# A change to a kernel

A Trainium2 kernel in Tile for eight cores. Each change is traced through the code before it is run; then its result is given, and at the end why.

## The inputs

From the reference program:

~~~python
kernel_name = 'mk_seq_preln_d1_jaxref_r8_52768e'
~~~

The reference program's inputs, by name, type and shape, before any split over the cores:

~~~text
L0_attn_x: bfloat16 [2, 1024, 128]
L0_attn_Wq: bfloat16 [128, 128]
L0_attn_bq: bfloat16 [128]
L0_attn_Wk: bfloat16 [128, 128]
L0_attn_bk: bfloat16 [128]
L0_attn_Wv: bfloat16 [128, 128]
L0_attn_bv: bfloat16 [128]
L0_attn_Wp: bfloat16 [128, 128]
L0_attn_bp: bfloat16 [128]
L0_attn_rel_bias_table: bfloat16 [32, 16]
L0_ffn_Wr: bfloat16 [128, 8]
L0_ffn_norm_w: bfloat16 [8, 128]
L0_ffn_Wg: bfloat16 [8, 128, 256]
L0_ffn_Wu: bfloat16 [8, 128, 256]
L0_ffn_Wd: bfloat16 [8, 256, 128]
L0_ffn_f_norm: bfloat16 [128]
L0_ffn_fWg: bfloat16 [128, 64]
L0_ffn_fWu: bfloat16 [128, 64]
L0_ffn_fWd: bfloat16 [64, 128]
~~~

## The kernel

This version passes the check below.

~~~python
import math
import ml_dtypes
import numpy as np
import concourse.bass as bass
from concourse import mybir
from concourse.kernels.custom_comms.mesh import tile_mesh_einops_device
F32 = mybir.dt.float32
FR = mybir.dt.float32r
BF = mybir.dt.bfloat16
AF = mybir.ActivationFunctionType
OP = mybir.AluOpType
GROUPS = [list(range(8))]
SCALE = 1.0 / math.sqrt(8.0)
NEAR = 240
def input_shard_spec():
    cols = ("core_b", "hbm")
    return {
        "L0_attn_x": ("core_a", None, None),
        "L0_attn_Wq": (None, cols),
        "L0_attn_Wk": (None, cols),
        "L0_attn_Wv": (None, cols),
        "L0_attn_bq": (cols,),
        "L0_attn_bk": (cols,),
        "L0_attn_rel_bias_table": (None, cols),
    }
def _bucket(n):
    n = np.maximum(n, 0)
    ns = np.maximum(n, 1).astype(np.float32)
    big = 16 + (np.log(ns / np.float32(16)) / np.float32(math.log(8.0)) * np.float32(16)).astype(np.int32)
    return np.where(n < 16, n, np.minimum(big, 31))
def _constants():
    bf = ml_dtypes.bfloat16
    inv = (1.0 / 10000.0 ** (np.arange(0, 8, 2, dtype=np.float32) / np.float32(8))).astype(np.float32)
    fr = np.arange(1024, dtype=np.float32)[:, None] * inv[None, :]
    fr = np.concatenate([fr, fr], -1)
    cos = np.cos(fr.astype(np.float64)).astype(np.float32)
    sin = np.sin(fr.astype(np.float64)).astype(np.float32)
    sin[:, :4] *= -1
    cs = np.concatenate([cos, sin], 1).reshape(8, 128, 16).transpose(1, 0, 2).copy()
    eye = np.eye(128, dtype=np.float32)
    p = np.arange(128)
    lstrict = (p[:, None] < p[None]).astype(np.float32)
    b = p // 64
    a_lt = (b[:, None] < b[None]).astype(np.float32)
    a_le = (b[:, None] <= b[None]).astype(np.float32)
    smask = np.tril(np.ones((8, 8), np.float32), -1)
    d = np.arange(128 + NEAR) - 127
    oh = np.zeros((33, d.size), np.float32)
    for k, dd in enumerate(d):
        if dd < 0:
            oh[32, k] = 1
        else:
            oh[int(_bucket(np.array(dd))), k] = 1
    f0 = np.concatenate([np.zeros((128, 64), np.float32), eye * (p < 64)], 1)
    f1 = np.concatenate([eye * (p >= 64), np.zeros((128, 64), np.float32)], 1)
    c2 = np.concatenate([eye[::-1], lstrict, a_lt, a_le, f0, f1], 1).astype(bf)
    return cs, eye, eye.astype(bf), c2, smask, oh.astype(bf)
def kernel(tc, ins, outs):
    with tc.manual_schedule():
        _body(tc, ins, outs)
def _body(tc, ins, outs):
    nc = tc.nc
    cs_np, eye_np, c1_np, c2_np, smask_np, oh_np = _constants()
    c_cs = nc.inline_tensor(cs_np, name="c_cs")
    c_eye = nc.inline_tensor(eye_np, name="c_eye")
    c_1 = nc.inline_tensor(c1_np, name="c_1")
    c_2 = nc.inline_tensor(c2_np, name="c_2")
    c_sm = nc.inline_tensor(smask_np, name="c_sm")
    c_oh = nc.inline_tensor(oh_np, name="c_oh")
    scr = nc.dram_tensor("toep", [4, 128 + NEAR], BF, kind="Internal")
    A = lambda n: ins["L0_attn_" + n]
    M = lambda n: ins["L0_ffn_" + n]
    x = A("x")
    out = outs[0]
    V, S, G, T = nc.vector, nc.scalar, nc.gpsimd, nc.tensor
    AX = mybir.AxisListType.X
    with (
        tc.sbuf_pool(name="const", bufs=1) as cp,
        tc.sbuf_pool(name="work", bufs=1) as wk,
        tc.sbuf_pool(name="pbuf", bufs=8) as pp,
        tc.sbuf_pool(name="act", bufs=3) as ap_,
        tc.psum_pool(name="psc", bufs=3) as psc,
        tc.psum_pool(name="ppv", bufs=1) as ppv,
        tc.psum_pool(name="pms", bufs=1) as pms,
    ):
        xn_ = [wk.tile([128, 4, 128], BF, name=f"x{v}") for v in range(2)]
        xsrc = lambda v: x[0, 512 * v:512 * v + 512, :].rearrange("(j p) c -> p j c", p=128)
        ident = cp.tile([128, 128], BF, name="ident")
        w = cp.tile([128, 96], BF, name="w")
        taug = cp.tile([33, 4], BF, name="taug")
        t31 = cp.tile([1, 4], BF, name="t31")
        oh = cp.tile([33, 128 + NEAR], BF, name="oh")
        bqk = cp.tile([128, 64], BF, name="bqk")
        cs = cp.tile([128, 8, 16], F32, name="cs")
        c2 = cp.tile([128, 768], BF, name="c2")
        rev_t = cp.tile([128, 128], BF, name="rev_t")
        rev = rev_t[:]
        lstr, a_lt, a_le = (c2[:, 128 * k:128 * k + 128] for k in range(3))
        sel = lambda v, b: c2[:, 384 + 192 * v + 64 * (1 - b):384 + 192 * v + 64 * (1 - b) + 128]
        nc.scalar.dma_start(out=ident[:], in_=c_1[:, :])
        nc.sync.dma_start(out=xn_[0][:], in_=xsrc(0))
        for k, n in enumerate(("Wq", "Wk", "Wv")):
            nc.sync.dma_start(out=w[:, 32 * k:32 * k + 32], in_=A(n)[:, :])
        nc.scalar.dma_start(out=oh[:], in_=c_oh[:, :])
        G.memset(taug[32:33, :], -30000.0)
        G.dma_start(out=taug[0:32, :], in_=A("rel_bias_table")[:, :])
        nc.sync.dma_start(out=cs[:], in_=c_cs[:, :, :])
        G.dma_start(out=t31[:], in_=A("rel_bias_table")[31:32, :])
        nc.sync.dma_start(out=bqk[:, 0:32], in_=A("bq")[:].unsqueeze(0).to_broadcast([128, 32]))
        nc.sync.dma_start(out=bqk[:, 32:64], in_=A("bk")[:].unsqueeze(0).to_broadcast([128, 32]))
        nc.sync.dma_start(out=xn_[1][:], in_=xsrc(1))
        nc.sync.dma_start(out=rev_t[:], in_=c_2[:, 0:128])
        avg = cp.tile([128, 128], BF, name="avg")
        V.memset(avg[:], 1.0 / 128)
        warm = cp.tile([1, 1], F32, name="warm")
        V.memset(warm[:], 0.0)
        S.activation(out=warm[:], in_=warm[:], func=AF.Exp)
        ones = cp.tile([1, 128], BF, name="ones")
        V.memset(ones[:], 1.0)
        mones = cp.tile([1, 128], BF, name="mones")
        V.memset(mones[:], -1.0)
        Qn = wk.tile([128, 8, 4, 32], BF, name="Qn")
        Kn = wk.tile([128, 8, 4, 32], BF, name="Kn")
        V.memset(Qn[:].rearrange("p j a c -> p (j a) c")[:, :, 24:32], 0.0)
        V.memset(Kn[:].rearrange("p j a c -> p (j a) c")[:, :, 24:32], 0.0)
        Vx = cp.tile([128, 8, 4, 36], FR, name="Vx")
        pwe = cp.tile([128, 8], F32, name="pwe")
        G.memset(pwe[:], -0.5)
        pwe3 = cp.tile([128, 3], F32, name="pwe3")
        G.memset(pwe3[:, 0:2], -0.5)
        G.memset(pwe3[:, 2:3], 0.5)
        ebase = cp.tile([128, 8], F32, name="ebase")
        G.memset(ebase[:], math.e)
        G.memset(Vx[:].bitcast(F32), 0.0)
        v0 = Vx[:].bitcast(F32)
        G.memset(bass.AP(tensor=v0.tensor, offset=v0.offset + 32, ap=[v0.ap[0], [144, 8], [37, 4]]), 1.0)
        vfr = Vx[:]
        wc = wk.tile([128, 96], F32, name="wc")
        whl = cp.tile([128, 2, 96], BF, name="whl")
        def centre():
            wm = pms.tile([128, 96], F32, name="wm", tag="ms")
            T.matmul(wm[:], lhsT=avg[:], rhs=w[:], start=True, stop=True)
            V.tensor_tensor(out=wc[:], in0=w[:], in1=wm[:], op=OP.subtract)
            V.tensor_copy(out=whl[:, 0, :], in_=wc[:])
            V.tensor_tensor(out=whl[:, 1, :], in0=wc[:], in1=whl[:, 0, :], op=OP.subtract)
        QT = cp.tile([128, 1024], BF, name="QT")
        KT = cp.tile([128, 1024], BF, name="KT")
        xT = wk.tile([128, 8, 128], BF, name="xT")
        L = [dict(), dict()]
        def ln_stats(v):
            d = L[v]
            st = wk.tile([128, 4, 6], F32, name=f"st{v}")
            for j in range(4):
                V.bn_stats(out=st[:, j, :], in_=xn_[v][:, j, :])
            dm = wk.tile([128, 4], F32, name=f"dm{v}")
            sv = wk.tile([128, 4], F32, name=f"sv{v}")
            rs = wk.tile([128, 4], F32, name=f"rs{v}")
            V.tensor_tensor(out=dm[:], in0=st[:, :, 1], in1=st[:, :, 4], op=OP.subtract)
            V.tensor_tensor(out=sv[:], in0=st[:, :, 2], in1=st[:, :, 5], op=OP.add)
            V.tensor_tensor(out=dm[:], in0=dm[:], in1=dm[:], op=OP.mult)
            V.tensor_scalar(out=sv[:], in0=sv[:], scalar1=1.0 / 128, scalar2=1e-5, op0=OP.mult, op1=OP.add)
            V.scalar_tensor_tensor(out=sv[:], in0=dm[:], scalar=0.25, in1=sv[:], op0=OP.mult, op1=OP.add)
            G.tensor_tensor(out=rs[:], in0=sv[:], in1=pwe[:, 0:4], op=OP.pow)
            d["rs"] = rs
        def ln_xT(v, eng):
            xps = psc.tile([128, 4, 128], BF, name=f"xps{v}", tag="sc")
            for j in range(4):
                T.transpose(out=xps[:, j, :], in_=xn_[v][:, j, :], identity=ident[:])
            if eng is S:
                S.copy(out=xT[:, 4 * v:4 * v + 4, :], in_=xps[:])
            else:
                V.tensor_copy(out=xT[:, 4 * v:4 * v + 4, :], in_=xps[:])
        def ln_proj(v):
            pj = (pms if v else psc).tile([128, 4, 128], F32, name=f"pj{v}", tag="ms" if v else "sc")
            pqk = pj[:].rearrange("p j c -> p (j c)")[:, 0:256].rearrange("p (j c) -> p j c", c=64)
            pv_ = pj[:].rearrange("p j c -> p (j c)")[:, 256:384].rearrange("p (j c) -> p j c", c=32)
            for j in range(4):
                for s_ in range(2):
                    T.matmul(pqk[:, j, :], lhsT=xT[:, 4 * v + j, :], rhs=whl[:, s_, 0:64], start=s_ == 0 and j == 0, stop=False)
                    T.matmul(pv_[:, j, :], lhsT=xT[:, 4 * v + j, :], rhs=whl[:, s_, 64:96], start=False, stop=s_ == 1 and j == 3)
            L[v]["pqk"], L[v]["pv"] = pqk, pv_
        def rope_bias(v, eng):
            J0 = 4 * v
            csv = cs[:, J0:J0 + 4, :]
            tb = lambda lo, hi: csv[:, :, lo:hi].unsqueeze(2).to_broadcast([128, 4, 8, hi - lo])
            bc = wk.tile([128, 4, 8, 8], F32, name=f"bc{v}")
            bt = wk.tile([128, 4, 8, 8], F32, name=f"bt{v}")
            bv_ = bqk[:].rearrange("p (h d) -> p h d", d=8).unsqueeze(1)
            eng.tensor_tensor(out=bc[:], in0=bv_.to_broadcast([128, 4, 8, 8]), in1=tb(0, 8), op=OP.mult)
            eng.tensor_tensor(out=bt[:, :, :, 0:4], in0=bv_[:, :, :, 4:8].to_broadcast([128, 4, 8, 4]), in1=tb(8, 12), op=OP.mult)
            eng.tensor_tensor(out=bt[:, :, :, 4:8], in0=bv_[:, :, :, 0:4].to_broadcast([128, 4, 8, 4]), in1=tb(12, 16), op=OP.mult)
            eng.tensor_tensor(out=bc[:], in0=bc[:], in1=bt[:], op=OP.add)
            L[v]["bc"] = bc
        def rope(v):
            d = L[v]
            pqk, rs = d["pqk"], d["rs"]
            csr = wk.tile([128, 4, 16], F32, name=f"csr{v}")
            V.tensor_tensor(out=csr[:], in0=cs[:, 4 * v:4 * v + 4, :], in1=rs[:].unsqueeze(2).to_broadcast([128, 4, 16]), op=OP.mult)
            tb = lambda lo, hi: csr[:, :, lo:hi].unsqueeze(2).to_broadcast([128, 4, 8, hi - lo])
            q4 = pqk.rearrange("p j (h d) -> p j h d", d=8)
            m1 = wk.tile([128, 4, 8, 8], F32, name=f"m1{v}")
            m2 = wk.tile([128, 4, 8, 8], F32, name=f"m2{v}")
            V.tensor_tensor(out=m1[:], in0=q4, in1=tb(0, 8), op=OP.mult)
            V.tensor_tensor(out=m2[:, :, :, 0:4], in0=q4[:, :, :, 4:8], in1=tb(8, 12), op=OP.mult)
            V.tensor_tensor(out=m2[:, :, :, 4:8], in0=q4[:, :, :, 0:4], in1=tb(12, 16), op=OP.mult)
            V.tensor_tensor(out=m1[:], in0=m1[:], in1=d["bc"][:], op=OP.add)
            rp = wk.tile([128, 2, 4, 32], F32, name=f"rp{v}")
            V.tensor_tensor(
                out=rp[:].rearrange("p q j c -> p j q c"),
                in0=m1[:].rearrange("p j (q a) d -> p j q (a d)", q=2),
                in1=m2[:].rearrange("p j (q a) d -> p j q (a d)", q=2), op=OP.add)
            d["rp"] = rp
        def hilo(v, eng):
            J0 = 4 * v
            rp = L[v]["rp"]
            q_r = rp[:, 0].rearrange("p j (a d) -> p (j a) d", d=8)
            k_r = rp[:, 1].rearrange("p j (a d) -> p (j a) d", d=8)
            qv = Qn[:, J0:J0 + 4].rearrange("p j a (s d) -> p (j a) s d", d=8)
            kv = Kn[:, J0:J0 + 4].rearrange("p j a (s d) -> p (j a) s d", d=8)
            cp_ = eng.copy if eng is S else eng.tensor_copy
            cp_(out=qv[:, :, 0:3:2, :], in_=q_r.unsqueeze(2).to_broadcast([128, 16, 2, 8]))
            cp_(out=kv[:, :, 0:2, :], in_=k_r.unsqueeze(2).to_broadcast([128, 16, 2, 8]))
            V.tensor_tensor(
                out=bass.AP(tensor=vfr.tensor, offset=vfr.offset + 144 * J0, ap=[vfr.ap[0], [144, 4], [44, 4], [1, 8]]),
                in0=L[v]["pv"].rearrange("p j (a d) -> p j a d", d=8),
                in1=L[v]["rs"][:].unsqueeze(2).unsqueeze(3).to_broadcast([128, 4, 4, 8]), op=OP.mult)
            V.tensor_tensor(out=qv[:, :, 1, :], in0=q_r, in1=qv[:, :, 0, :], op=OP.subtract)
            V.tensor_tensor(out=kv[:, :, 2, :], in0=k_r, in1=kv[:, :, 0, :], op=OP.subtract)
        def qkT(v, eng):
            J0 = 4 * v
            if v:
                both = pms.tile([128, 2, 4, 128], BF, name="qk_ps", tag="ms")
                qps, kps = both[:, 0], both[:, 1]
            else:
                qps = psc.tile([128, 4, 128], BF, name=f"qps{v}", tag="sc")[:]
                kps = psc.tile([128, 4, 128], BF, name=f"kps{v}", tag="sc")[:]
            for j in range(4):
                T.transpose(out=qps[:, j, :], in_=Qn[:, J0 + j].rearrange("p a c -> p (a c)"), identity=ident[:])
            V.tensor_copy(out=QT[:, 512 * v:512 * v + 512], in_=qps.rearrange("p j t -> p (j t)"))
            for j in range(4):
                T.transpose(out=kps[:, j, :], in_=Kn[:, J0 + j].rearrange("p a c -> p (a c)"), identity=ident[:])
            kdst = KT[:, 512 * v:512 * v + 512]
            if eng is S:
                S.copy(out=kdst, in_=kps.rearrange("p j t -> p (j t)"))
            else:
                V.tensor_copy(out=kdst, in_=kps.rearrange("p j t -> p (j t)"))
        hank = wk.tile([128, 4, NEAR], BF, name="hank")
        EB = cp.tile([128, 4, NEAR], F32, name="EB")
        def toeplitz():
            fps = pms.tile([4, 128 + NEAR], F32, name="fps", tag="ms")
            T.matmul(fps[:], lhsT=taug[:], rhs=oh[:], start=True, stop=True)
            fsb = wk.tile([4, 128 + NEAR], BF, name="fsb")
            S.copy(out=fsb[:], in_=fps[:])
            nc.sync.dma_start(out=scr[:, :], in_=fsb[:])
            sa = scr[:, :]
            nc.sync.dma_start(out=hank[:], in_=bass.AP(tensor=sa.tensor, offset=0, ap=[[1, 128], [128 + NEAR, 4], [1, NEAR]]))
        def near_factors(h):
            eps_ = ppv.tile([128, 2, NEAR], F32, name=f"eps{h}", tag="pv")
            T.matmul(eps_[:], lhsT=rev, rhs=hank[:, 2 * h:2 * h + 2, :], start=True, stop=False)
            T.matmul(eps_[:], lhsT=mones[:], rhs=t31[:, 2 * h:2 * h + 2].unsqueeze(2).to_broadcast([1, 2, NEAR]), start=False, stop=True)
            S.activation(out=EB[:, 2 * h:2 * h + 2, :], in_=eps_[:], func=AF.Exp, scale=SCALE)
        ln_stats(0)
        ln_xT(0, S)
        centre()
        toeplitz()
        rope_bias(0, V)
        ln_proj(0)
        ln_xT(1, S)
        ln_proj(1)
        rope(0)
        hilo(0, S)
        rope_bias(1, G)
        qkT(0, S)
        ln_stats(1)
        pid = nc.sync.partition_id()
        eye = cp.tile([128, 128], F32, name="eye")
        wp = cp.tile([128, 128], BF, name="wp")
        bvb = cp.tile([128, 1], BF, name="bvb")
        bpr = cp.tile([1, 128], BF, name="bpr")
        xs = wk.tile([128, 8, 32], BF, name="xs")
        nc.sync.dma_start(out=c2[:], in_=c_2[:, 128:896])
        nc.sync.dma_start(out=xs[:], in_=x[0, :, :].rearrange("(i p) c -> p i c", p=128)[:, :, bass.ds((pid % 4) * 32, 32)])
        nc.sync.dma_start(out=eye[:], in_=c_eye[:, :])
        nc.sync.dma_start(out=wp[:], in_=A("Wp")[:, :])
        nc.sync.dma_start(out=bvb[:], in_=A("bv")[:].unsqueeze(1))
        nc.sync.dma_start(out=bpr[:], in_=A("bp")[:].unsqueeze(0))
        wr_b = cp.tile([128, 8], BF, name="wr_b")
        nc.sync.dma_start(out=wr_b[:], in_=M("Wr")[:, :])
        nwt = cp.tile([128, 9], BF, name="nwt")
        nc.sync.dma_start(out=nwt[:, 0:8], in_=M("norm_w")[:, :].rearrange("e c -> c e"))
        nc.sync.dma_start(out=nwt[:, 8:9], in_=M("f_norm")[:].unsqueeze(1))
        wgu_r = wk.tile([128, 8, 2, 256], BF, name="wgu_r")
        fgu_r = wk.tile([128, 2, 64], BF, name="fgu_r")
        wd = cp.tile([128, 8, 2, 128], BF, name="wd")
        fwd = cp.tile([64, 128], BF, name="fwd")
        nc.sync.dma_start(out=wgu_r[:, :, 0, :], in_=M("Wg").rearrange("e c f -> c e f"))
        nc.sync.dma_start(out=wgu_r[:, :, 1, :], in_=M("Wu").rearrange("e c f -> c e f"))
        nc.sync.dma_start(out=fgu_r[:, 0, :], in_=M("fWg")[:, :])
        nc.sync.dma_start(out=fgu_r[:, 1, :], in_=M("fWu")[:, :])
        nc.sync.dma_start(out=wd[:], in_=M("Wd").rearrange("e (k p) h -> p e k h", p=128))
        nc.sync.dma_start(out=fwd[:], in_=M("fWd")[:, :])
        smask = cp.tile([128, 8], F32, name="smask")
        nc.sync.dma_start(out=smask[:], in_=c_sm[bass.ds(pid, 1), :].to_broadcast([128, 8]))
        wgu = cp.tile([128, 8, 2, 256], BF, name="wgu")
        fgu = cp.tile([128, 2, 64], BF, name="fgu")
        nwf = cp.tile([128, 9], F32, name="nwf")
        wr = cp.tile([128, 8], F32, name="wr")
        xrc = wk.tile([128, 2, 128], F32, name="xrc")
        xrx = wk.tile([128, 8, 32], BF, name="xrx")
        ohb = wk.tile([128, 2, 8], BF, name="ohb")
        bvm = wk.tile([128, 128], BF, name="bvm")
        def x_exchange():
            tile_mesh_einops_device(tc, xrx[:], xs[:], rearrange="R (t S) i c -> S (i t) R c", replica_groups=GROUPS)
        def small_consts():
            G.tensor_copy(out=bvm[:], in_=bvb[:].to_broadcast([128, 128]))
            G.tensor_copy(out=wr[:], in_=wr_b[:])
            G.tensor_copy(out=nwf[:], in_=nwt[:])
        def scale_w(e):
            V.tensor_scalar(out=wgu[:, e], in0=wgu_r[:, e], scalar1=nwf[:, e:e + 1], scalar2=None, op0=OP.mult)
            if e == 7:
                V.tensor_scalar(out=fgu[:], in0=fgu_r[:], scalar1=nwf[:, 8:9], scalar2=None, op0=OP.mult)
        def residual():
            rr = pms.tile([128, 2, 128], F32, name="rr", tag="ms")
            for v in range(2):
                T.matmul(rr[:, v, :], lhsT=bvm[:], rhs=wp[:], start=True, stop=False)
                T.matmul(rr[:, v, :], lhsT=ones[:], rhs=bpr[:], start=False, stop=False)
                for b in range(2):
                    T.matmul(rr[:, v, :], lhsT=sel(v, b), rhs=xrx[:, 4 * b:4 * b + 4, :].rearrange("p r c -> p (r c)"), start=False, stop=b == 1)
            V.tensor_copy(out=xrc[:], in_=rr[:])
        pairs = []
        for v in range(2):
            c0 = 512 * v
            tl = []
            for J in range(4 + 4 * v):
                qs = max(128 * J, c0)
                it = (J, qs, c0 + 512 - qs, 256 if J == 3 + 4 * v else 0)
                if it[3]:
                    tl[-1].append(it)
                else:
                    tl.append([it])
            if v:
                tl = tl[4:] + tl[3::-1]
            for ti, items in enumerate(tl):
                pairs.append(dict(v=v, items=items, first=ti == 0, last=ti == len(tl) - 1, tot=items[-1][3] + items[-1][2],
                                  c0=c0, nm=f"{v}_{items[0][0]}", s=[None, None], P=[None, None]))
        pvt = [None, None]
        def scores(m):
            if m >= len(pairs):
                return
            d = pairs[m]
            for pr in range(2):
                d["s"][pr] = psc.tile([128, 2, 512], F32, name=f"s{d['nm']}_{pr}", tag="sc")
            nI = len(d["items"])
            for k, (J, qs, wdt, off) in enumerate(d["items"]):
                for a in range(4):
                    T.matmul(d["s"][a // 2][:, a % 2, off:off + wdt], lhsT=KT[32 * a:32 * a + 32, 128 * J:128 * J + 128],
                             rhs=QT[32 * a:32 * a + 32, qs:qs + wdt], start=k == 0, stop=k == nI - 1, tile_position=(32 * a, 0))
        def expo(m, pr):
            d = pairs[m]
            P = pp.tile([128, 2, 512], FR, name=f"P{d['nm']}_{pr}", tag="P")
            d["P"][pr] = P
            S.activation(out=P[:, :, 0:d["tot"]], in_=d["s"][pr][:, :, 0:d["tot"]], func=AF.Exp, scale=SCALE)
        def near(m, pr, eng):
            d = pairs[m]
            for (J, qs, wdt, off) in d["items"]:
                u0 = qs - 128 * J
                nw = min(NEAR - u0, wdt)
                if nw > 0:
                    sl = d["P"][pr][:, :, off:off + nw]
                    eng.tensor_tensor(out=sl, in0=sl.bitcast(F32), in1=EB[:, 2 * pr:2 * pr + 2, u0:u0 + nw], op=OP.mult)
        def pvmm(m, prs=(0, 1)):
            if m < 0:
                return
            d = pairs[m]
            if d["first"] and 0 in prs:
                pvt[d["v"]] = ppv.tile([36, 512], F32, name=f"pv{d['v']}", tag="pv")
            pv = pvt[d["v"]]
            c0 = d["c0"]
            for pr in prs:
                for k, (J, qs, wdt, off) in enumerate(d["items"]):
                    for i in range(2):
                        T.matmul(pv[:, qs - c0:qs - c0 + wdt], lhsT=Vx[:, J, 2 * pr + i, :], rhs=d["P"][pr][:, i, off:off + wdt],
                                 start=d["first"] and pr == 0 and i == 0 and k == 0, stop=d["last"] and pr == 1 and i == 1 and k == len(d["items"]) - 1)
        yrt = [None, None]
        ysbt = [None, None]
        def y_evac(v):
            pv = pvt[v]
            ysb = wk.tile([36, 512], F32, name=f"ysb{v}")
            ysbt[v] = ysb
            V.tensor_copy(out=ysb[:, 0:256], in_=pv[:, 0:256])
            if v:
                S.copy(out=ysb[:, 256:512], in_=pv[:, 256:512])
            else:
                V.tensor_copy(out=ysb[:, 256:512], in_=pv[:, 256:512])
        def y_out(v):
            ysb = ysbt[v]
            yt = pms.tile([128, 4, 36], F32, name=f"yt{v}", tag="ms")
            for i in range(4):
                T.transpose(out=yt[:, i, :], in_=ysb[:, 128 * i:128 * i + 128], identity=eye[0:36, 0:36])
            rec = wk.tile([128, 4, 4], F32, name=f"rec{v}")
            V.reciprocal(out=rec[:], in_=yt[:, :, 32:36])
            yn = wk.tile([128, 4, 32], F32, name=f"yn{v}")
            V.tensor_tensor(
                out=yn[:].rearrange("p i (a d) -> p i a d", d=8), in0=yt[:, :, 0:32].rearrange("p i (a d) -> p i a d", d=8),
                in1=rec[:].unsqueeze(3).to_broadcast([128, 4, 4, 8]), op=OP.mult)
            yr = wk.tile([64, 8, 32], F32, name=f"yr{v}")
            tile_mesh_einops_device(tc, yr[:], yn[:], rearrange="R (t S) i c -> S (i t) R c", replica_groups=GROUPS)
            yrt[v] = yr
        R = [dict(), dict()]
        def route_units(v):
            d = R[v]
            def u0():
                yr = yrt[v]
                yp = pms.tile([128, 2, 64], F32, name=f"yp{v}", tag="ms")
                for b in range(2):
                    T.transpose(out=yp[:, b, :], in_=yr[:, 4 * b:4 * b + 4, :].rearrange("p r c -> p (r c)"), identity=eye[0:64, 0:64])
                d["yp"] = yp
            def u1():
                yh = wk.tile([128, 128], BF, name=f"yh{v}")
                yl = wk.tile([128, 128], BF, name=f"yl{v}")
                ypf = d["yp"][:].rearrange("p b t -> p (b t)")
                if v:
                    S.copy(out=yh[:], in_=ypf)
                else:
                    V.tensor_copy(out=yh[:], in_=ypf)
                V.tensor_tensor(out=yl[:], in0=ypf, in1=yh[:], op=OP.subtract)
                d["yh"], d["yl"] = yh, yl
            def u2():
                z = pms.tile([128, 128], F32, name=f"z{v}", tag="ms")
                T.matmul(z[:], lhsT=d["yh"][:], rhs=wp[:], start=True, stop=False)
                T.matmul(z[:], lhsT=d["yl"][:], rhs=wp[:], start=False, stop=True)
                d["z"] = z
            def u3():
                x2 = wk.tile([128, 128], F32, name=f"x2_{v}")
                V.tensor_tensor(out=x2[:], in0=d["z"][:], in1=xrc[:, v, :], op=OP.add)
                st = wk.tile([128, 6], F32, name=f"st2_{v}")
                mv = wk.tile([128, 2], F32, name=f"mv{v}")
                V.bn_stats(out=st[:], in_=x2[:])
                V.bn_aggr(out=mv[:], in_=st[:])
                va = wk.tile([128, 3], F32, name=f"va{v}")
                V.tensor_scalar(out=va[:, 0:3:2], in0=mv[:, 1:2].to_broadcast([128, 2]), scalar1=1.0 + 1e-6, scalar2=1e-11, op0=OP.mult, op1=OP.add)
                pw = wk.tile([128, 3], F32, name=f"pw{v}")
                G.tensor_tensor(out=pw[:, 0:1], in0=va[:, 0:1], in1=pwe3[:, 0:1], op=OP.pow)
                V.tensor_scalar(out=va[:, 1:2], in0=mv[:, 1:2], scalar1=1e-5, scalar2=None, op0=OP.add)
                G.tensor_tensor(out=pw[:, 1:3], in0=va[:, 1:3], in1=pwe3[:, 1:3], op=OP.pow)
                d.update(x2=x2, mv=mv, pw=pw)
            def u4():
                h = wk.tile([128, 128], F32, name=f"h{v}")
                V.tensor_scalar(out=h[:], in0=d["x2"][:], scalar1=d["mv"][:, 0:1], scalar2=d["pw"][:, 0:1], op0=OP.subtract, op1=OP.mult)
                hp = pms.tile([128, 128], F32, name=f"hp{v}", tag="ms")
                T.transpose(out=hp[:], in_=h[:], identity=eye[:])
                d["hp"] = hp
            def u5():
                hTf = wk.tile([128, 128], F32, name=f"hTf{v}")
                hTb = wk.tile([128, 128], BF, name=f"hTb{v}")
                V.tensor_copy(out=hTb[:], in_=d["hp"][:])
                if v:
                    S.copy(out=hTf[:], in_=d["hp"][:])
                else:
                    V.tensor_copy(out=hTf[:], in_=d["hp"][:])
                d["hTb"], d["hTf"] = hTb, hTf
            def u6():
                lp = pms.tile([128, 8], F32, name=f"lp{v}", tag="ms")
                T.matmul(lp[:], lhsT=d["hTf"][:], rhs=wr[:], start=True, stop=True)
                d["lp"] = lp
            def u7():
                pw = d["pw"]
                lg = wk.tile([128, 8], F32, name=f"lg{v}")
                V.tensor_scalar(out=lg[:], in0=d["lp"][:], scalar1=pw[:, 1:2], scalar2=pw[:, 2:3], op0=OP.mult, op1=OP.mult)
                m8 = wk.tile([128, 8], F32, name=f"m8{v}")
                V.max(out=m8[:], in_=lg[:])
                lm = wk.tile([128, 8], F32, name=f"lm{v}")
                V.tensor_scalar(out=lm[:], in0=lg[:], scalar1=m8[:, 0:1], scalar2=None, op0=OP.subtract)
                ex = wk.tile([128, 8], F32, name=f"ex{v}")
                G.tensor_tensor(out=ex[:], in0=ebase[:], in1=lm[:], op=OP.pow)
                ohf = wk.tile([128, 8], F32, name=f"ohf{v}")
                V.tensor_scalar(out=ohf[:], in0=lg[:], scalar1=m8[:, 1:2], scalar2=None, op0=OP.is_ge)
                V.tensor_copy(out=ohb[:, v, :], in_=ohf[:])
                d.update(ex=ex, ohf=ohf)
            def u8():
                xn = wk.tile([128, 128], F32, name=f"xn{v}")
                G.tensor_scalar(out=xn[:], in0=d["x2"][:], scalar1=d["mv"][:, 0:1], scalar2=d["pw"][:, 1:2], op0=OP.subtract, op1=OP.mult)
                base = wk.tile([128, 128], F32, name=f"base{v}")
                G.tensor_tensor(out=base[:], in0=d["x2"][:], in1=xn[:], op=OP.add)
                d.update(xn=xn, base=base)
            def u9():
                sm = wk.tile([128, 2], F32, name=f"sm{v}")
                V.reduce_sum(out=sm[:, 0:1], in_=d["ex"][:], axis=AX)
                V.reciprocal(out=sm[:, 1:2], in_=sm[:, 0:1])
                wt = wk.tile([128, 8], F32, name=f"wt{v}")
                V.scalar_tensor_tensor(out=wt[:], in0=d["ex"][:], scalar=sm[:, 1:2], in1=d["ohf"][:], op0=OP.mult, op1=OP.mult)
                sw = wk.tile([128, 1], F32, name=f"sw{v}")
                V.reduce_sum(out=sw[:], in_=wt[:], axis=AX)
                accp = wk.tile([128, 128], F32, name=f"accp{v}")
                G.tensor_scalar(out=accp[:], in0=d["xn"][:], scalar1=sw[:], scalar2=None, op0=OP.mult)
                acc = wk.tile([128, 128], F32, name=f"acc{v}")
                d.update(wt=wt, acc=acc, accp=accp)
            return [u0, u1, u2, u3, u4, u5, u6, u7, u8, u9]
        def e_up(v, g):
            d = R[v]
            gu = psc.tile([128, 2, 512], F32, name=f"gu{v}_{g}", tag="sc")
            d["gu", g] = gu
            if g == 4:
                for k in range(2):
                    T.matmul(gu[0:64, 0, 128 * k:128 * k + 128], lhsT=fgu[:, k, :], rhs=d["hTb"][:], start=True, stop=True)
                return
            for k in range(2):
                for q in range(4):
                    e, f = 2 * g + q // 2, q % 2
                    T.matmul(gu[:, k, 128 * q:128 * q + 128], lhsT=wgu[:, e, k, 128 * f:128 * f + 128], rhs=d["hTb"][:], start=True, stop=True)
        def e_act(v, g):
            d = R[v]
            gu = d["gu", g]
            pr, wd_ = (64, 128) if g == 4 else (128, 512)
            ga = ap_.tile([pr, wd_], BF, name=f"ga{v}_{g}", tag="ga")
            S.activation(out=ga[:], in_=gu[0:pr, 0, 0:wd_], func=AF.Gelu)
            d["ga", g] = ga
        def e_mul(v, g):
            d = R[v]
            gu = d["gu", g]
            pr, wd_ = (64, 128) if g == 4 else (128, 512)
            at = ap_.tile([pr, wd_], BF, name=f"at{v}_{g}", tag="at")
            src = gu[0:64, 0, 128:256] if g == 4 else gu[:, 1, :]
            V.tensor_tensor(out=at[:], in0=d["ga", g][:], in1=src, op=OP.mult)
            d["at", g] = at
        def e_dn(v, g):
            d = R[v]
            at = d["at", g]
            if g == 4:
                T.matmul(d["gu", 4][:, 1, 0:128], lhsT=at[:], rhs=fwd[:], start=True, stop=True)
                return
            D = d["gu", g][:, 0, 0:256].rearrange("p (i c) -> p i c", i=2)
            d["D", g] = D
            for i in range(2):
                for f in range(2):
                    T.matmul(D[:, i, :], lhsT=at[:, 256 * i + 128 * f:256 * i + 128 * f + 128], rhs=wd[:, 2 * g + i, f, :], start=f == 0, stop=f == 1)
        def e_acc(v, g):
            d = R[v]
            if g == 4:
                fo = wk.tile([128, 128], F32, name=f"fo{v}")
                S.copy(out=fo[:], in_=d["gu", 4][:, 1, 0:128])
                d["fo"] = fo
                return
            acc, wt = d["acc"], d["wt"]
            if g == 3:
                V.tensor_tensor(out=acc[:], in0=acc[:], in1=d["accp"][:], op=OP.add)
            for i in range(2):
                e = 2 * g + i
                D = d["D", g][:, i, :]
                if i == 1 and g < 3:
                    t = ap_.tile([128, 128], F32, name=f"t{v}_{g}", tag="t")
                    S.activation(out=t[:], in_=D, func=AF.Copy, scale=wt[:, e:e + 1])
                    G.tensor_tensor(out=d["accp"][:], in0=d["accp"][:], in1=t[:], op=OP.add)
                elif e == 0:
                    V.tensor_scalar(out=acc[:], in0=D, scalar1=wt[:, e:e + 1], scalar2=None, op0=OP.mult)
                else:
                    V.scalar_tensor_tensor(out=acc[:], in0=D, scalar=wt[:, e:e + 1], in1=acc[:], op0=OP.mult, op1=OP.add)
        gat = wk.tile([128, 8, 16], BF, name="gat")
        def count_gather():
            tile_mesh_einops_device(tc, gat[:], ohb[:].rearrange("p v e -> p (v e)"), repeat="R p c -> S p R c", replica_groups=GROUPS)
        def positions():
            gs = wk.tile([128, 16], BF, name="gs")
            gl = wk.tile([128, 16], BF, name="gl")
            gmk = wk.tile([128, 8, 16], F32, name="gmk")
            with nc.allow_low_precision(reason="counts up to 8 are exact in bf16"):
                V.reduce_sum(out=gs[:], in_=gat[:].rearrange("p r c -> p c r"), axis=AX)
                V.tensor_tensor(out=gmk[:], in0=gat[:], in1=smask[:].unsqueeze(2).to_broadcast([128, 8, 16]), op=OP.mult)
                V.reduce_sum(out=gl[:], in_=gmk[:].rearrange("p r c -> p c r"), axis=AX)
            pos = pms.tile([128, 2, 8], F32, name="pos", tag="ms")
            for v in range(2):
                T.matmul(pos[:, v, :], lhsT=(lstr, a_le)[v], rhs=gs[:, 0:8], start=True, stop=False)
                T.matmul(pos[:, v, :], lhsT=(a_lt, lstr)[v], rhs=gs[:, 8:16], start=False, stop=False)
                T.matmul(pos[:, v, :], lhsT=ident[:], rhs=gl[:, 8 * v:8 * v + 8], start=False, stop=True)
            ov = wk.tile([128, 2, 2], F32, name="ov")
            dr = wk.tile([128, 2, 8], F32, name="dr")
            for v in range(2):
                V.scalar_tensor_tensor(out=dr[:, v, :], in0=pos[:, v, :], scalar=512.0, in1=R[v]["ohf"][:], op0=OP.is_ge, op1=OP.mult)
            V.reduce_max(out=ov[:, 0, :], in_=dr[:], axis=AX)
            V.tensor_scalar(out=ov[:, 1, :], in0=ov[:, 0, :], scalar1=-1.0, scalar2=1.0, op0=OP.mult, op1=OP.add)
            for v in range(2):
                R[v]["ov"], R[v]["nov"] = ov[:, 0, v:v + 1], ov[:, 1, v:v + 1]
        def fin_base(v):
            d = R[v]
            fb = wk.tile([128, 128], F32, name=f"fb{v}")
            V.scalar_tensor_tensor(out=fb[:], in0=d["fo"][:], scalar=d["ov"], in1=d["base"][:], op0=OP.mult, op1=OP.add)
            d["fb"] = fb
        def final(v):
            d = R[v]
            res = wk.tile([128, 128], BF, name=f"res{v}")
            V.scalar_tensor_tensor(out=res[:], in0=d["acc"][:], scalar=d["nov"], in1=d["fb"][:], op0=OP.mult, op1=OP.add)
            ev = wk.tile([128, 8, 128], BF, name=f"ev{v}")
            tile_mesh_einops_device(tc, ev[:], res[:], repeat="R p c -> S p R c", replica_groups=GROUPS)
            for b in range(2):
                (nc.sync, nc.scalar)[b].dma_start(out=out[b, 512 * v:512 * v + 512, :].rearrange("(k r) c -> k r c", r=8), in_=ev[64 * b:64 * b + 64])
        r0, r1 = route_units(0), route_units(1)
        fill = {
            (0, 1): [lambda: near_factors(0), lambda: near_factors(1), lambda: rope(1), lambda: hilo(1, G)],
            (1, 0): [lambda: qkT(1, V)],
            (1, 1): [lambda: near(0, 0, V), lambda: near(0, 1, G)],
            (2, 0): [small_consts, x_exchange],
            (2, 1): [lambda: near(1, 0, V), lambda: near(1, 1, G)],
            (3, 0): [lambda: near(2, 0, V), lambda: near(2, 1, G)],
            (3, 1): [lambda: scale_w(0), lambda: scale_w(1)],
            (4, 0): [lambda: near(3, 0, V), lambda: near(3, 1, G)],
            (4, 1): [lambda: y_evac(0), lambda: near(4, 0, V), lambda: near(4, 1, G)],
            (5, 1): [lambda: y_out(0), lambda: near(5, 0, V), lambda: near(5, 1, G)],
            (6, 0): [lambda: scale_w(2), lambda: scale_w(3)],
            (6, 1): [residual, lambda: near(6, 0, V), lambda: near(6, 1, G)],
            (7, 0): [lambda: scale_w(4), lambda: scale_w(5)],
            (7, 1): [r0[0], r0[1], lambda: scale_w(6), lambda: scale_w(7)],
            (8, 1): [r0[2], r0[3]],
            (9, 1): [r0[4], r0[5]],
        }
        pv_after = {2: [0], 3: [1], 4: [2], 5: [3], 6: [4], 7: [5], 8: [6, 7], 9: [8]}
        NP = len(pairs)
        scores(0)
        for m in range(NP):
            expo(m, 0)
            for f in fill.get((m, 0), []):
                f()
            expo(m, 1)
            scores(m + 1)
            for k in pv_after.get(m, []):
                pvmm(k)
            for f in fill.get((m, 1), []):
                f()
        pvmm(NP - 1)
        y_evac(1)
        y_out(1)
        r0[6]()
        r0[7]()
        r0[8]()
        r0[9]()
        wrm2 = cp.tile([1, 1], F32, name="wrm2")
        S.activation(out=wrm2[:], in_=warm[:], func=AF.Gelu)
        e_up(0, 0)
        e_up(0, 1)
        e_up(0, 4)
        e_act(0, 0)
        e_act(0, 1)
        e_act(0, 4)
        e_mul(0, 0)
        e_dn(0, 0)
        e_mul(0, 1)
        r1[0]()
        r1[1]()
        e_dn(0, 1)
        r1[2]()
        e_acc(0, 0)
        e_mul(0, 4)
        e_up(0, 2)
        e_act(0, 2)
        r1[3]()
        e_dn(0, 4)
        e_acc(0, 4)
        e_acc(0, 1)
        r1[4]()
        r1[5]()
        e_up(1, 0)
        r1[6]()
        e_mul(0, 2)
        e_act(1, 0)
        r1[7]()
        count_gather()
        e_dn(0, 2)
        e_up(0, 3)
        e_act(0, 3)
        e_mul(1, 0)
        e_acc(0, 2)
        e_mul(0, 3)
        e_dn(1, 0)
        e_dn(0, 3)
        e_up(1, 1)
        e_act(1, 1)
        r1[8]()
        r1[9]()
        e_acc(0, 3)
        e_acc(1, 0)
        e_mul(1, 1)
        e_up(1, 4)
        e_act(1, 4)
        positions()
        fin_base(0)
        final(0)
        e_dn(1, 1)
        e_up(1, 2)
        e_act(1, 2)
        e_mul(1, 4)
        e_dn(1, 4)
        e_acc(1, 1)
        e_mul(1, 2)
        e_up(1, 3)
        e_act(1, 3)
        e_acc(1, 4)
        fin_base(1)
        e_dn(1, 2)
        e_mul(1, 3)
        e_acc(1, 2)
        e_dn(1, 3)
        e_acc(1, 3)
        final(1)
~~~

## The check

Each version is built for the chip and then run in the instruction-level simulator with its race detector on. The run must end, and the outputs must be finite and agree with the reference within bounds. A version can fail by a data race, a semaphore race, a deadlock, NaN or inf, wrong values, a read of memory that it has not written, or a refusal by the build. The simulator fills memory that was never written with NaN and refuses most reads of bytes that still belong to an earlier tile. Tile gives a tile its slot at its first write; tiles of one tag take their slots in the order in which the code first writes them, while other ready work may be reordered; a deadlock over slots is found when the kernel is built.

## Change 1, to the kernel above

~~~diff
--- before.py
+++ after.py
@@ -152,6 +152,10 @@
             st = wk.tile([128, 4, 6], F32, name=f"st{v}")
             for j in range(4):
                 V.bn_stats(out=st[:, j, :], in_=xn_[v][:, j, :])
+            d["st"] = st
+        def ln_rstd(v):
+            d = L[v]
+            st = d["st"]
             dm = wk.tile([128, 4], F32, name=f"dm{v}")
             sv = wk.tile([128, 4], F32, name=f"sv{v}")
             rs = wk.tile([128, 4], F32, name=f"rs{v}")
@@ -203,27 +207,34 @@
             V.tensor_tensor(out=m1[:], in0=q4, in1=tb(0, 8), op=OP.mult)
             V.tensor_tensor(out=m2[:, :, :, 0:4], in0=q4[:, :, :, 4:8], in1=tb(8, 12), op=OP.mult)
             V.tensor_tensor(out=m2[:, :, :, 4:8], in0=q4[:, :, :, 0:4], in1=tb(12, 16), op=OP.mult)
-            V.tensor_tensor(out=m1[:], in0=m1[:], in1=d["bc"][:], op=OP.add)
+            V.tensor_tensor(out=m1[:], in0=m1[:], in1=m2[:], op=OP.add)
+            d["m1"] = m1
+        def rope_end(v):
+            d = L[v]
+            m1 = d["m1"]
             rp = wk.tile([128, 2, 4, 32], F32, name=f"rp{v}")
             V.tensor_tensor(
                 out=rp[:].rearrange("p q j c -> p j q c"),
                 in0=m1[:].rearrange("p j (q a) d -> p j q (a d)", q=2),
-                in1=m2[:].rearrange("p j (q a) d -> p j q (a d)", q=2), op=OP.add)
+                in1=d["bc"][:].rearrange("p j (q a) d -> p j q (a d)", q=2), op=OP.add)
             d["rp"] = rp
-        def hilo(v, eng):
+        def v_evac(v):
+            V.tensor_tensor(
+                out=bass.AP(tensor=vfr.tensor, offset=vfr.offset + 576 * v, ap=[vfr.ap[0], [144, 4], [44, 4], [1, 8]]),
+                in0=L[v]["pv"].rearrange("p j (a d) -> p j a d", d=8),
+                in1=L[v]["rs"][:].unsqueeze(2).unsqueeze(3).to_broadcast([128, 4, 4, 8]), op=OP.mult)
+        def hilo(v, qc, kc, mid=None):
             J0 = 4 * v
             rp = L[v]["rp"]
             q_r = rp[:, 0].rearrange("p j (a d) -> p (j a) d", d=8)
             k_r = rp[:, 1].rearrange("p j (a d) -> p (j a) d", d=8)
             qv = Qn[:, J0:J0 + 4].rearrange("p j a (s d) -> p (j a) s d", d=8)
             kv = Kn[:, J0:J0 + 4].rearrange("p j a (s d) -> p (j a) s d", d=8)
-            cp_ = eng.copy if eng is S else eng.tensor_copy
-            cp_(out=qv[:, :, 0:3:2, :], in_=q_r.unsqueeze(2).to_broadcast([128, 16, 2, 8]))
-            cp_(out=kv[:, :, 0:2, :], in_=k_r.unsqueeze(2).to_broadcast([128, 16, 2, 8]))
-            V.tensor_tensor(
-                out=bass.AP(tensor=vfr.tensor, offset=vfr.offset + 144 * J0, ap=[vfr.ap[0], [144, 4], [44, 4], [1, 8]]),
-                in0=L[v]["pv"].rearrange("p j (a d) -> p j a d", d=8),
-                in1=L[v]["rs"][:].unsqueeze(2).unsqueeze(3).to_broadcast([128, 4, 4, 8]), op=OP.mult)
+            qc(out=qv[:, :, 0:3:2, :], in_=q_r.unsqueeze(2).to_broadcast([128, 16, 2, 8]))
+            kc(out=kv[:, :, 0:2, :], in_=k_r.unsqueeze(2).to_broadcast([128, 16, 2, 8]))
+            v_evac(v)
+            if mid:
+                mid()
             V.tensor_tensor(out=qv[:, :, 1, :], in0=q_r, in1=qv[:, :, 0, :], op=OP.subtract)
             V.tensor_tensor(out=kv[:, :, 2, :], in0=k_r, in1=kv[:, :, 0, :], op=OP.subtract)
         def qkT(v, eng):
@@ -254,24 +265,28 @@
             nc.sync.dma_start(out=scr[:, :], in_=fsb[:])
             sa = scr[:, :]
             nc.sync.dma_start(out=hank[:], in_=bass.AP(tensor=sa.tensor, offset=0, ap=[[1, 128], [128 + NEAR, 4], [1, NEAR]]))
-        def near_factors(h):
-            eps_ = ppv.tile([128, 2, NEAR], F32, name=f"eps{h}", tag="pv")
-            T.matmul(eps_[:], lhsT=rev, rhs=hank[:, 2 * h:2 * h + 2, :], start=True, stop=False)
-            T.matmul(eps_[:], lhsT=mones[:], rhs=t31[:, 2 * h:2 * h + 2].unsqueeze(2).to_broadcast([1, 2, NEAR]), start=False, stop=True)
-            S.activation(out=EB[:, 2 * h:2 * h + 2, :], in_=eps_[:], func=AF.Exp, scale=SCALE)
+        def near_factors():
+            eps_ = psc.tile([128, 2, 512], F32, name="eps_", tag="sc")
+            for h in range(2):
+                o = eps_[:, h, 0:2 * NEAR].rearrange("p (a u) -> p a u", a=2)
+                T.matmul(o, lhsT=rev, rhs=hank[:, 2 * h:2 * h + 2, :], start=True, stop=False)
+                T.matmul(o, lhsT=mones[:], rhs=t31[:, 2 * h:2 * h + 2].unsqueeze(2).to_broadcast([1, 2, NEAR]), start=False, stop=True)
+            S.activation(out=EB[:].rearrange("p (h a) u -> p h (a u)", h=2), in_=eps_[:, :, 0:2 * NEAR], func=AF.Exp, scale=SCALE)
         ln_stats(0)
+        ln_rstd(0)
         ln_xT(0, S)
         centre()
         toeplitz()
-        rope_bias(0, V)
+        rope_bias(0, G)
         ln_proj(0)
         ln_xT(1, S)
         ln_proj(1)
         rope(0)
-        hilo(0, S)
-        rope_bias(1, G)
+        ln_stats(1)
+        rope_end(0)
+        hilo(0, S.copy, S.copy, mid=lambda: ln_rstd(1))
+        rope_bias(1, V)
         qkT(0, S)
-        ln_stats(1)
         pid = nc.sync.partition_id()
         eye = cp.tile([128, 128], F32, name="eye")
         wp = cp.tile([128, 128], BF, name="wp")
@@ -564,7 +579,7 @@
             gmk = wk.tile([128, 8, 16], F32, name="gmk")
             with nc.allow_low_precision(reason="counts up to 8 are exact in bf16"):
                 V.reduce_sum(out=gs[:], in_=gat[:].rearrange("p r c -> p c r"), axis=AX)
-                V.tensor_tensor(out=gmk[:], in0=gat[:], in1=smask[:].unsqueeze(2).to_broadcast([128, 8, 16]), op=OP.mult)
+                G.tensor_tensor(out=gmk[:], in0=gat[:], in1=smask[:].unsqueeze(2).to_broadcast([128, 8, 16]), op=OP.mult)
                 V.reduce_sum(out=gl[:], in_=gmk[:].rearrange("p r c -> p c r"), axis=AX)
             pos = pms.tile([128, 2, 8], F32, name="pos", tag="ms")
             for v in range(2):
@@ -582,7 +597,8 @@
         def fin_base(v):
             d = R[v]
             fb = wk.tile([128, 128], F32, name=f"fb{v}")
-            V.scalar_tensor_tensor(out=fb[:], in0=d["fo"][:], scalar=d["ov"], in1=d["base"][:], op0=OP.mult, op1=OP.add)
+            G.tensor_scalar(out=fb[:], in0=d["fo"][:], scalar1=d["ov"], scalar2=None, op0=OP.mult)
+            G.tensor_tensor(out=fb[:], in0=fb[:], in1=d["base"][:], op=OP.add)
             d["fb"] = fb
         def final(v):
             d = R[v]
@@ -591,25 +607,29 @@
             ev = wk.tile([128, 8, 128], BF, name=f"ev{v}")
             tile_mesh_einops_device(tc, ev[:], res[:], repeat="R p c -> S p R c", replica_groups=GROUPS)
             for b in range(2):
-                (nc.sync, nc.scalar)[b].dma_start(out=out[b, 512 * v:512 * v + 512, :].rearrange("(k r) c -> k r c", r=8), in_=ev[64 * b:64 * b + 64])
+                nc.sync.dma_start(out=out[b, 512 * v:512 * v + 512, :].rearrange("(k r) c -> k r c", r=8), in_=ev[64 * b:64 * b + 64])
         r0, r1 = route_units(0), route_units(1)
         fill = {
-            (0, 1): [lambda: near_factors(0), lambda: near_factors(1), lambda: rope(1), lambda: hilo(1, G)],
-            (1, 0): [lambda: qkT(1, V)],
-            (1, 1): [lambda: near(0, 0, V), lambda: near(0, 1, G)],
+            (0, 1): [near_factors, lambda: rope(1), lambda: rope_end(1), lambda: hilo(1, V.tensor_copy, G.tensor_copy)],
+            (0, 2): [lambda: qkT(1, V)],
+            (1, 2): [lambda: near(0, 0, V), lambda: near(0, 1, G)],
             (2, 0): [small_consts, x_exchange],
-            (2, 1): [lambda: near(1, 0, V), lambda: near(1, 1, G)],
+            (2, 2): [lambda: near(1, 0, V), lambda: near(1, 1, G)],
             (3, 0): [lambda: near(2, 0, V), lambda: near(2, 1, G)],
-            (3, 1): [lambda: scale_w(0), lambda: scale_w(1)],
+            (3, 2): [lambda: scale_w(0), lambda: scale_w(1)],
             (4, 0): [lambda: near(3, 0, V), lambda: near(3, 1, G)],
-            (4, 1): [lambda: y_evac(0), lambda: near(4, 0, V), lambda: near(4, 1, G)],
-            (5, 1): [lambda: y_out(0), lambda: near(5, 0, V), lambda: near(5, 1, G)],
+            (4, 1): [residual],
+            (4, 2): [lambda: y_evac(0), lambda: near(4, 0, V), lambda: near(4, 1, G)],
+            (5, 1): [lambda: y_out(0)],
+            (5, 2): [lambda: near(5, 0, V), lambda: near(5, 1, G)],
             (6, 0): [lambda: scale_w(2), lambda: scale_w(3)],
-            (6, 1): [residual, lambda: near(6, 0, V), lambda: near(6, 1, G)],
-            (7, 0): [lambda: scale_w(4), lambda: scale_w(5)],
-            (7, 1): [r0[0], r0[1], lambda: scale_w(6), lambda: scale_w(7)],
-            (8, 1): [r0[2], r0[3]],
-            (9, 1): [r0[4], r0[5]],
+            (6, 2): [lambda: near(6, 0, V), lambda: near(6, 1, G), lambda: scale_w(4), lambda: scale_w(5)],
+            (7, 1): [r0[0], r0[1]],
+            (7, 2): [r0[2], r0[3], lambda: scale_w(6)],
+            (8, 1): [r0[4], r0[5]],
+            (8, 2): [lambda: scale_w(7)],
+            (9, 1): [r0[6], r0[7]],
+            (9, 2): [lambda: e_up(0, 0)],
         }
         pv_after = {2: [0], 3: [1], 4: [2], 5: [3], 6: [4], 7: [5], 8: [6, 7], 9: [8]}
         NP = len(pairs)
@@ -619,59 +639,62 @@
             for f in fill.get((m, 0), []):
                 f()
             expo(m, 1)
+            if m == 0:
+                for f in fill[0, 1]:
+                    f()
             scores(m + 1)
+            if m:
+                for f in fill.get((m, 1), []):
+                    f()
             for k in pv_after.get(m, []):
                 pvmm(k)
-            for f in fill.get((m, 1), []):
+            for f in fill.get((m, 2), []):
                 f()
         pvmm(NP - 1)
         y_evac(1)
         y_out(1)
-        r0[6]()
-        r0[7]()
-        r0[8]()
-        r0[9]()
         wrm2 = cp.tile([1, 1], F32, name="wrm2")
         S.activation(out=wrm2[:], in_=warm[:], func=AF.Gelu)
-        e_up(0, 0)
         e_up(0, 1)
         e_up(0, 4)
         e_act(0, 0)
         e_act(0, 1)
         e_act(0, 4)
+        r0[8]()
+        r0[9]()
         e_mul(0, 0)
         e_dn(0, 0)
         e_mul(0, 1)
         r1[0]()
         r1[1]()
-        e_dn(0, 1)
         r1[2]()
         e_acc(0, 0)
+        r1[3]()
+        e_dn(0, 1)
         e_mul(0, 4)
+        e_dn(0, 4)
         e_up(0, 2)
         e_act(0, 2)
-        r1[3]()
-        e_dn(0, 4)
-        e_acc(0, 4)
-        e_acc(0, 1)
         r1[4]()
         r1[5]()
         e_up(1, 0)
+        e_act(1, 0)
         r1[6]()
+        e_acc(0, 1)
         e_mul(0, 2)
-        e_act(1, 0)
         r1[7]()
         count_gather()
+        e_acc(0, 4)
         e_dn(0, 2)
         e_up(0, 3)
         e_act(0, 3)
         e_mul(1, 0)
+        e_dn(1, 0)
         e_acc(0, 2)
         e_mul(0, 3)
-        e_dn(1, 0)
-        e_dn(0, 3)
         e_up(1, 1)
         e_act(1, 1)
+        e_dn(0, 3)
         r1[8]()
         r1[9]()
         e_acc(0, 3)
@@ -679,19 +702,19 @@
         e_mul(1, 1)
         e_up(1, 4)
         e_act(1, 4)
+        e_dn(1, 1)
         positions()
-        fin_base(0)
-        final(0)
-        e_dn(1, 1)
         e_up(1, 2)
         e_act(1, 2)
         e_mul(1, 4)
         e_dn(1, 4)
         e_acc(1, 1)
+        fin_base(0)
         e_mul(1, 2)
+        e_acc(1, 4)
+        final(0)
         e_up(1, 3)
         e_act(1, 3)
-        e_acc(1, 4)
         fin_base(1)
         e_dn(1, 2)
         e_mul(1, 3)
~~~

### Trace

1. The diff, hunk by hunk.
 - `ln_stats` is split. `st` now passes through `d["st"]` to a new `ln_rstd`.
 - `rope` adds `m2` to `m1`. A new `rope_end` adds `bc` into `rp`. `v_evac` becomes a function with offset `576 * v`. `hilo` takes two copy callables and a `mid` hook.
 - `near_factors` becomes one call, with one `[128, 2, 512]` F32 tile on tag `sc` in place of two on `pv`.
 - In the prologue, `rope_bias(0)` goes to G and `rope_bias(1)` to V, and `ln_stats(1)` moves earlier.
 - `gmk` moves to G. `fin_base` becomes two G instructions. Both output DMAs go on sync.
 - `fill` gains a slot 2. `residual`, `y_out(0)` and the r0 units move, and `e_up(0, 0)` moves into `(9, 2)`.
 - The tail is reordered: `e_acc(0, 1)`, `e_acc(0, 4)`, `e_act(1, 0)`, `e_dn` calls, `fin_base`, `final`.

2. `ln_stats`/`ln_rstd`. Is `rs1` written before use? `ln_rstd(1)` runs as `mid` in `hilo(0, ...)`. Its readers are `rope(1)` (`csr`) and `v_evac(1)`, both in `fill[0,1]`, which comes later. `st1` is written by `ln_stats(1)` before `rope_end(0)`. `ln_rstd(0)` directly follows `ln_stats(0)`. This closes.

3. Rope arithmetic. The old sum was (m1 + bc) + m2; the new one is (m1 + m2) + bc. `bc` and `m2` are both `[128, 4, 8, 8]`, so the same `p j (q a) d` rearrange fits. `bc0` is written by G in `rope_bias(0, G)` before `rope_end(0)`. `bc1` is written by V in `rope_bias(1, V)` before `rope_end(1)`. Only rounding differs.

4. `v_evac` offset. 576 * v equals 144 * 4v, so v=1 gives 576 in both forms. The `hilo(1, V.tensor_copy, G.tensor_copy)` copies read `rp` and write `Qn`/`Kn`, all SBUF, so G touches no PSUM. The PSUM operand `pv` stays on V.

5. `near_factors` on `sc`. A slot is 2 x 512 x 4 = 4096 bytes, two banks. Three slots use 6 banks, and `ppv` and `pms` one each: 8 of 8.
 - Each `o` is 480 fp32 (1920 bytes) inside one bank, with its own `start=True`. The Trainium skill's PSUM page says `first_mm` clears bits only in the bank of the output, so h=1 leaves h=0 alone.
 - `EB` viewed as `p h (a u)` has h step 480 and a contiguous run of 480, matching `eps_[:, :, 0:480]`.
 - Order on `sc` is `s0_0`, `s0_1`, `eps_`, `s1_0`, `s1_1`. `eps_` takes the third slot, and both `expo(0, *)` precede `scores(1)`. No cycle here.

6. The loop by hand. At m=0, `expo(0,0)`, `expo(0,1)`, `fill[0,1]`, `scores(1)`, then `(0,2)` with `qkT(1, V)`. `pairs` has 3 entries for v=0 and 7 for v=1, in the order J = 4, 5, [6,7], 3, 2, 1, 0. `scores(3)`, first to need the second half of QT/KT, is issued at m=2, after `qkT(1)`.
 - At m=4: `near(3)` at (4,0), `residual`, `pvmm(2)`, then `y_evac(0)` at (4,2). `pvmm(3)`, which takes the single `pv` slot, comes at m=5.
 - At m=6: `near(6)` at (6,2); `pvmm(6)` at m=8. Pair 7 has u0 = 512 - 256 = 256 > 240, so no `near` is owed for it.
 - At m=9: `r0[6]`, `r0[7]` at (9,1), then `pvmm(8)`, `e_up(0,0)`. `hTb` came from `r0[5]` at (8,1); `wgu[0:2]` from (3,2).

7. Tag `ms`, one slot. Order: wm, fps, pj1, qk_ps, rr, yt0, yp0, z0, hp0, lp0, yt1, yp1, z1, hp1, lp1, pos. Each tile's last reader is issued before the next first write: `r0[7]` reads lp0 at (9,1) before `y_out(1)`, and `r1[7]` reads lp1 before `positions`. `residual` at (4,1) has `xrx` from `(2,0)` and `bvm` from `small_consts`. Closes.

8. G work in `positions` and `fin_base`. `gat`, `smask`, `gmk`, `fo`, `ov` and `base` are all SBUF tiles. `fo0` is written by `e_acc(0, 4)` before `fin_base(0)`, `fo1` by `e_acc(1, 4)` before `fin_base(1)`. `ov` comes from `positions()`. Legal and written.

9. Tag `sc` in the tail, three slots. First writes: gu0_0, gu0_1, gu0_4, gu0_2, gu1_0, gu0_3, gu1_1, gu1_4, gu1_2, gu1_3. gu0_0 takes a slot freed by pair 8; gu0_1 and gu0_4 take those of pair 9. `e_up(0, 2)` is issued after `e_acc(0, 0)`, the last reader of gu0_0, so it has a slot. Live then: gu0_1, gu0_4, gu0_2.

10. Which slot does gu1_0 get at `e_up(1, 0)`? gu0_1 is last read by `e_acc(0, 1)`, gu0_4 by `e_acc(0, 4)`, and gu0_2 by `e_acc(0, 2)`. In the new order all three come after `e_up(1, 0)`. In the old order `e_acc(0, 4)` and `e_acc(0, 1)` came before it, leaving two slots free.

11. Does the wait resolve in engine order? `e_acc(0, 1)` takes i=0 on V, but i=1 is `S.activation(out=t[:], in_=D, func=AF.Copy, ...)` on S. `e_acc(0, 4)` is `S.copy(out=fo[:], ...)`, also on S. The new order puts `e_act(1, 0)`, an S activation reading gu1_0, ahead of both.
 - S: `e_act(1, 0)` waits for `e_up(1, 0)`.
 - PE: `e_up(1, 0)` waits for a slot.
 - The slots of gu0_1 and gu0_4 wait for S instructions behind `e_act(1, 0)`.
 - gu0_2 waits for `e_dn(0, 2)` on PE, behind `e_up(1, 0)`.
 The Trainium skill's TensorE page gives ScalarE strict FIFO order, and PE reorders only weight loads. With instructions in code order, this is a closed cycle.

12. Could reordering break it? A scheduler free to hoist ready work could place the Copy of `e_acc(0, 1)` before `e_act(1, 0)`, since it depends on `e_dn(0, 1)` and `wt` and not on gu1_0. But the kernel body runs under `with tc.manual_schedule():`, whose name indicates that the written order is kept. Its implementation is not printed, so some doubt remains.

13. The rest of the tail. `e_up(0, 3)` would follow `e_acc(0, 1)` and `e_acc(0, 4)`; `e_up(1, 1)` follows `e_acc(0, 2)`; `e_up(1, 4)` follows `e_acc(0, 3)` and `e_acc(1, 0)`; `e_up(1, 3)` follows `e_acc(1, 1)` and `e_acc(1, 4)`. Tags `ga`, `at` and `t` have three slots each, and their older readers are issued in time. gu1_0 is the only spot.

14. Weighing. Values, shapes, memories and the other tags close. The one fault is the slot wait of gu1_0: with three `sc` slots held, the readers that would free two of them sit on S behind `e_act(1, 0)`, and the third needs PE work behind `e_up(1, 0)`. In written order the build is expected to find a deadlock over slots; only reordering of ready S work would save it.

Verdict before the run: it deadlocks (chance of passing: 27 in 100).

### Result

The version deadlocked.

~~~text
concourse.bass_interp.DeadlockException: Deadlock detected!
Tile gu1_0_756 (needed by I-757, InstMatmult from kernel.py::525) is waiting for a slot of tag 'sc' of pool 'psc' (bufs=3); all of that tag's slots are held by gu0_1_664, gu0_2_737, gu0_4_673.
If the tiles on a line above must be live at the same time, raise bufs= for their tag or give some of them another tag.
Core 0, ins I-758, InstMatmult from kernel.py::525 deadlocked waiting for instruction I-757, InstMatmult from kernel.py::525 to start in instruction I-758
Core 0, ins I-759, InstMatmult from kernel.py::525 deadlocked waiting for instruction I-758, InstMatmult from kernel.py::525 to start in instruction I-759
Core 0, ins I-761, InstMatmult from kernel.py::525 deadlocked waiting for instruction I-760, InstMatmult from kernels/tile_own_6
~~~

## Why change 1 failed

Another version passed the same check. Against the failing version:

~~~diff
--- before.py
+++ after.py
@@ -513,12 +513,14 @@
             return [u0, u1, u2, u3, u4, u5, u6, u7, u8, u9]
         def e_up(v, g):
             d = R[v]
-            gu = psc.tile([128, 2, 512], F32, name=f"gu{v}_{g}", tag="sc")
-            d["gu", g] = gu
             if g == 4:
+                gu = ppv.tile([128, 2, 256], F32, name=f"gu{v}_{g}", tag="pv")
+                d["gu", g] = gu
                 for k in range(2):
                     T.matmul(gu[0:64, 0, 128 * k:128 * k + 128], lhsT=fgu[:, k, :], rhs=d["hTb"][:], start=True, stop=True)
                 return
+            gu = psc.tile([128, 2, 512], F32, name=f"gu{v}_{g}", tag="sc")
+            d["gu", g] = gu
             for k in range(2):
                 for q in range(4):
                     e, f = 2 * g + q // 2, q % 2
@@ -656,30 +658,30 @@
         wrm2 = cp.tile([1, 1], F32, name="wrm2")
         S.activation(out=wrm2[:], in_=warm[:], func=AF.Gelu)
         e_up(0, 1)
-        e_up(0, 4)
         e_act(0, 0)
         e_act(0, 1)
+        r0[8]()
+        e_mul(0, 0)
+        e_up(0, 4)
         e_act(0, 4)
-        r0[8]()
+        e_dn(0, 0)
         r0[9]()
-        e_mul(0, 0)
-        e_dn(0, 0)
         e_mul(0, 1)
         r1[0]()
         r1[1]()
         r1[2]()
+        e_up(0, 2)
+        e_act(0, 2)
         e_acc(0, 0)
         r1[3]()
         e_dn(0, 1)
         e_mul(0, 4)
         e_dn(0, 4)
-        e_up(0, 2)
-        e_act(0, 2)
         r1[4]()
         r1[5]()
         e_up(1, 0)
+        r1[6]()
         e_act(1, 0)
-        r1[6]()
         e_acc(0, 1)
         e_mul(0, 2)
         r1[7]()
@@ -691,33 +693,33 @@
         e_mul(1, 0)
         e_dn(1, 0)
         e_acc(0, 2)
-        e_mul(0, 3)
         e_up(1, 1)
         e_act(1, 1)
+        e_mul(0, 3)
         e_dn(0, 3)
         r1[8]()
         r1[9]()
+        e_acc(1, 0)
+        e_up(1, 2)
+        e_act(1, 2)
+        e_mul(1, 1)
+        e_dn(1, 1)
         e_acc(0, 3)
-        e_acc(1, 0)
-        e_mul(1, 1)
         e_up(1, 4)
         e_act(1, 4)
-        e_dn(1, 1)
         positions()
-        e_up(1, 2)
-        e_act(1, 2)
+        e_up(1, 3)
+        e_act(1, 3)
+        e_mul(1, 2)
         e_mul(1, 4)
+        e_dn(1, 2)
         e_dn(1, 4)
         e_acc(1, 1)
+        e_acc(1, 4)
         fin_base(0)
-        e_mul(1, 2)
-        e_acc(1, 4)
         final(0)
-        e_up(1, 3)
-        e_act(1, 3)
+        e_mul(1, 3)
         fin_base(1)
-        e_dn(1, 2)
-        e_mul(1, 3)
         e_acc(1, 2)
         e_dn(1, 3)
         e_acc(1, 3)
~~~

The fault is a wait for a slot of tag `sc`, whose pool `psc` has `bufs=3`. The message names gu1_0 as waiting on gu0_1, gu0_2 and gu0_4.

After gu0_0 is released by `e_acc(0, 0)`, `e_up(0, 2)` takes its slot. At `e_up(1, 0)` the three holders still have readers later in the code: `e_acc(0, 1)`, `e_acc(0, 4)` and `e_acc(0, 2)`. The change moved the first two behind `e_up(1, 0)`, and put `e_act(1, 0)` ahead of both.

The i=1 read in `e_acc(0, 1)`, `S.activation(out=t[:], in_=D, ...)`, and the `S.copy` of `e_acc(0, 4)` then queue on S behind `e_act(1, 0)`, which needs gu1_0. gu0_2 needs `e_dn(0, 2)`, behind `e_up(1, 0)` on TensorE. The message prints only the TensorE side, so the S link is likely, read from the code. The passing kernel issued `e_acc(0, 4)` and `e_acc(0, 1)` before `e_up(1, 0)`.

The repair's `gu = ppv.tile([128, 2, 256], F32, ...)` with `tag="pv"` takes gu0_4 out of `sc`, so gu0_0, gu0_1 and gu0_2 are the holders and `e_acc(0, 0)` frees one in time. It is a cure: its 2 x 256 x 4 = 2048 bytes fit the one bank that tag `pv` already holds, so it takes no further PSUM. The deciding rule, that a tile waits for a free slot of its tag, is in the message; the order on each engine is the written one, kept by the `tc.manual_schedule()` around the kernel body.

On a chip. The build stops while the instructions are being ordered, so no program exists and nothing reaches a chip.

The trace in hindsight. The forecast was right, and by the cause reported. Steps 10 and 11 decided it: gu1_0 as the waiting tile, with gu0_1, gu0_4 and gu0_2 as holders, is what the message prints.

Recounted: 3 and 7 pairs, pair 7 at u0 = 256, the `sc` order of first writes, 576 * v, and 6 + 1 + 1 banks all hold.

Step 12 rested on the name `manual_schedule`, whose code is not printed. The result settles that doubt: no reordering broke the cycle. The S half of the cycle in step 11 stays likely, since the message names no S instruction. Step 13's view of the later slots was not run.

To carry over. When a change reorders calls around a tag with few slots, list at each new first write the holders and the last reader of each, and check that at least one last reader does not queue behind something that needs the new tile.
